# A change to a kernel

A Trainium2 kernel in Tile for eight cores. Each change is traced through the code before it is run; then its result is given, and at the end why.

## The inputs

From the reference program:

~~~python
kernel_name = 'mk_seq_postln_d1_jaxref_r4_1978d0'
~~~

The reference program's inputs, by name, type and shape, before any split over the cores:

~~~text
L0_attn_x: bfloat16 [4, 1024, 256]
L0_attn_Wq: bfloat16 [256, 256]
L0_attn_Wk: bfloat16 [256, 256]
L0_attn_Wv: bfloat16 [256, 256]
L0_attn_Wfc: bfloat16 [256, 256]
L0_ffn_router_weight: bfloat16 [32, 256]
L0_ffn_router_bias: bfloat16 [32]
L0_ffn_gate_w: bfloat16 [32, 128, 256]
L0_ffn_up_w: bfloat16 [32, 128, 256]
L0_ffn_down_w: bfloat16 [32, 256, 128]
L0_ffn_shared_gate_w: bfloat16 [256, 256]
L0_ffn_shared_up_w: bfloat16 [256, 256]
L0_ffn_shared_down_w: bfloat16 [256, 256]
~~~

## The kernel

This version passes the check below.

~~~python
import concourse.bass as bass
from concourse import mybir
from concourse.masks import make_identity
BF = mybir.dt.bfloat16
F32 = mybir.dt.float32
F16 = mybir.dt.float16
I32 = mybir.dt.int32
AF = mybir.ActivationFunctionType
OP = mybir.AluOpType
AX = mybir.AxisListType
def input_shard_spec():
    return {"L0_attn_x": (("core_a", "core_b"), "hbm", None)}
def layernorm(nc, sm, h, out, mag, tag):
    st = sm.tile([128, 4, 6], F32, name="st" + tag)
    mv = sm.tile([128, 4, 2], F32, name="mv" + tag)
    for j in range(4):
        nc.vector.bn_stats(out=st[:, j, :], in_=h(j))
    for j in range(4):
        nc.vector.bn_aggr(out=mv[:, j, :], in_=st[:, j, :])
    ve = sm.tile([128, 4], F32, name="ve" + tag)
    nc.vector.tensor_scalar(out=ve[:], in0=mv[:, :, 1], scalar1=1e-5, scalar2=None, op0=OP.add)
    rs = sm.tile([128, 4], F32, name="rs" + tag)
    nc.gpsimd.tensor_tensor(out=rs[:], in0=ve[:], in1=mag[:], op=OP.pow)
    nm = sm.tile([128, 4], F32, name="nm" + tag)
    nc.vector.scalar_tensor_tensor(out=nm[:], in0=mv[:, :, 0], scalar=-1.0, in1=rs[:], op0=OP.mult, op1=OP.mult)
    for j in range(4):
        if j % 2:
            nc.vector.tensor_scalar(out=out[:, j, :], in0=h(j), scalar1=mv[:, j, 0:1], scalar2=rs[:, j:j + 1],
                                    op0=OP.subtract, op1=OP.mult)
        else:
            nc.scalar.activation(out[:, j, :], h(j), AF.Identity, bias=nm[:, j:j + 1], scale=rs[:, j:j + 1])
def kernel(tc, ins, outs):
    nc = tc.nc
    out = outs[0]
    V, A, G, PE = nc.vector, nc.scalar, nc.gpsimd, nc.tensor
    x = ins["L0_attn_x"][:, :, :].rearrange("a b c -> (a b) c")
    gw = ins["L0_ffn_gate_w"][:, :, :].rearrange("e i h -> (e i) h")
    uw = ins["L0_ffn_up_w"][:, :, :].rearrange("e i h -> (e i) h")
    dw = ins["L0_ffn_down_w"][:, :, :].rearrange("e h i -> (e h) i")
    with tc.sbuf_pool(name="sb", bufs=1) as sb, tc.sbuf_pool(name="sm", bufs=1) as sm, \
            tc.tile_pool(name="dr", bufs=1, space=bass.MemoryType.DRAM) as dr, tc.sbuf_pool(name="wk", bufs=3) as wk:
        xp_ = sb.tile([128, 4, 256], BF, name="xp_")
        wq = sb.tile([128, 2, 256], BF, name="wq")
        wkk = sb.tile([128, 2, 256], BF, name="wkk")
        wv = sb.tile([128, 2, 256], BF, name="wv")
        rb1 = sm.tile([128, 32], BF, name="rb1")
        A.dma_start(out=xp_[:], in_=x.rearrange("(j p) c -> p j c", p=128))
        nc.sync.dma_start(out=wq[:], in_=ins["L0_attn_Wq"][:, :].rearrange("(b p) c -> p b c", p=128))
        A.dma_start(out=wkk[:], in_=ins["L0_attn_Wk"][:, :].rearrange("(b p) c -> p b c", p=128))
        nc.sync.dma_start(out=wv[:], in_=ins["L0_attn_Wv"][:, :].rearrange("(b p) c -> p b c", p=128))
        A.dma_start(out=rb1[:], in_=ins["L0_ffn_router_bias"][:].unsqueeze(0).to_broadcast([128, 32]))
        xT = sb.tile([128, 2, 512], BF, name="xT")
        WqkT = sb.tile([128, 2, 512], BF, name="WqkT")
        WvP = sb.tile([128, 2, 16, 2, 16], BF, name="WvP")
        WfT = sb.tile([128, 2, 256], BF, name="WfT")
        WrT = sb.tile([128, 2, 32], BF, name="WrT")
        sgT = sb.tile([128, 2, 256], BF, name="sgT")
        suT = sb.tile([128, 2, 256], BF, name="suT")
        sdT = sb.tile([128, 2, 256], BF, name="sdT")
        GT = sb.tile([128, 2, 4096], BF, name="GT")
        UT = sb.tile([128, 2, 4096], BF, name="UT")
        DT = sb.tile([128, 8192], BF, name="DT")
        tr = nc.sync.dma_start_transpose
        tr(out=WfT[:], in_=ins["L0_attn_Wfc"][:, :])
        tr(out=WrT[:], in_=ins["L0_ffn_router_weight"][:, :])
        tr(out=sgT[:], in_=ins["L0_ffn_shared_gate_w"][:, :])
        tr(out=suT[:], in_=ins["L0_ffn_shared_up_w"][:, :])
        tr(out=sdT[:], in_=ins["L0_ffn_shared_down_w"][:, :])
        for ck in range(8):
            r5 = slice(512 * ck, 512 * ck + 512)
            r10 = slice(1024 * ck, 1024 * ck + 1024)
            tr(out=GT[:, :, r5], in_=gw[r5, :])
            tr(out=UT[:, :, r5], in_=uw[r5, :])
            tr(out=DT[:, r10].unsqueeze(1), in_=dw[r10, :])
        idb = sb.tile([128, 128], BF, name="idb")
        make_identity(nc, idb[:])
        pi = sm.tile([128, 1], I32, name="pi")
        G.iota(pi[:], pattern=[[0, 1]], base=0, channel_multiplier=1)
        WfP = sb.tile([128, 2, 16, 256], BF, name="WfP")
        G.memset(WfP[:].rearrange("p a b c -> p (a b c)").bitcast(F32), 0.0)
        wz = sb.tile([128, 512], BF, name="wz")
        V.memset(wz[:], 0.0)
        mag = sm.tile([128, 4], F32, name="mag")
        V.memset(mag[:], -0.5)
        dum = sm.tile([128, 4], F32, name="dum")
        A.activation(dum[:], mag[:], AF.Exp)
        idh = sb.tile([128, 128], F16, name="idh")
        V.tensor_copy(idh[:], idb[:])
        pb = sm.tile([128, 2], I32, name="pb")
        V.tensor_single_scalar(out=pb[:, 0:1], in_=pi[:], scalar=1, op=OP.bitwise_and)
        V.tensor_single_scalar(out=pb[:, 1:2], in_=pi[:], scalar=16, op=OP.bitwise_and)
        mo = sm.tile([128, 2], F32, name="mo")
        ms = sm.tile([128, 2], F32, name="ms")
        V.tensor_copy(mo[:, 1:2], pb[:, 0:1])
        V.tensor_scalar(out=ms[:, 1:2], in0=pb[:, 1:2], scalar1=0.0625, scalar2=None, op0=OP.mult)
        V.tensor_scalar(out=mo[:, 0:1], in0=mo[:, 1:2], scalar1=-1.0, scalar2=1.0, op0=OP.mult, op1=OP.add)
        V.tensor_scalar(out=ms[:, 0:1], in0=ms[:, 1:2], scalar1=-1.0, scalar2=1.0, op0=OP.mult, op1=OP.add)
        wfd = dr.tile([256, 256], BF, name="wfd")
        G.dma_start(out=wfd[:, :].rearrange("(k p) o -> p k o", p=128), in_=WfT[:])
        for j in range(4):
            for s2 in range(2):
                G.dma_start(out=WfP[32 * j + 16 * s2:32 * j + 16 * s2 + 16, s2],
                            in_=wfd[:, :].rearrange("(h d) o -> d h o", d=16))
        Esel = sb.tile([32, 32, 128], F16, name="Esel")
        G.memset(Esel[:].rearrange("p a b -> p (a b)"), 1.0)
        G.affine_select(out=Esel[:], in_=Esel[:], pattern=[[-1, 32], [0, 128]], compare_op=OP.is_equal, fill=0.0,
                        base=0, channel_multiplier=1)
        ng = sm.tile([128, 32], I32, name="ng")
        G.iota(ng[:], pattern=[[1, 32]], base=0, channel_multiplier=0)
        nidx = sm.tile([128, 32], F32, name="nidx")
        G.tensor_scalar(out=nidx[:], in0=ng[:], scalar1=-1e-30, scalar2=None, op0=OP.mult)
        rb = sm.tile([128, 32], F32, name="rb")
        G.tensor_copy(rb[:], rb1[:])
        x1h = sb.tile([128, 4, 256], F16, name="x1h")
        x1T = sb.tile([128, 2, 512], F16, name="x1T")
        with tc.psum_pool(name="pa", bufs=1) as pa:
            def bank(shape, dt, name, b):
                return pa.tile(shape, dt, tag=name, name=name, offset=2048 * b)
            wm = bank([128, 512], F32, "wm", 3)
            for _ in range(10):
                PE.matmul(wm[:], lhsT=wz[:, 0:128], rhs=wz[:], start=True, stop=True)
            tp = [bank([128, 1024], BF, f"tp{i}", i) for i in range(3)]
            for j in range(4):
                for k in range(2):
                    PE.transpose(tp[0][:, 512 * k + 128 * j:512 * k + 128 * j + 128], xp_[:, j, 128 * k:128 * k + 128],
                                 idb[:])
            V.tensor_copy(xT[:].rearrange("p k r -> p (k r)"), tp[0][:])
            for w, o in ((wq, 0), (wkk, 256)):
                for b in range(2):
                    for k in range(2):
                        PE.transpose(tp[1][:, 512 * k + o + 128 * b:512 * k + o + 128 * b + 128],
                                     w[:, b, 128 * k:128 * k + 128], idb[:])
            A.copy(WqkT[:].rearrange("p k r -> p (k r)"), tp[1][:])
            for b in range(2):
                for k in range(2):
                    PE.transpose(tp[2][:, 256 * k + 128 * b:256 * k + 128 * b + 128], wv[:, b, 128 * k:128 * k + 128],
                                 idb[:])
            V.tensor_copy(WvP[:].rearrange("p k t o d -> p (k t) o d"),
                          tp[2][:, 0:512].rearrange("p (t d) -> p t d", d=16).unsqueeze(2).to_broadcast([128, 32, 2, 16]))
            xq = xT[:].rearrange("p k (q T) -> p k T q", T=4)
            qk = [bank([128, 512], F32, f"qk{T}", 4 + T) for T in range(4)]
            QKp = sb.tile([128, 4, 2, 16, 2, 16], F16, name="QKp")
            QKT = sb.tile([128, 4, 2, 32, 16], F16, name="QKT")
            K2 = sb.tile([128, 4, 16, 16], F16, name="K2")
            for T in range(4):
                for k in range(2):
                    PE.matmul(qk[T][:], lhsT=xq[:, k, T], rhs=WqkT[:, k, :], start=(k == 0), stop=(k == 1))
                for o in range(2):
                    dst = QKp[:, T, :, :, o, :].rearrange("p a h d -> p (a h) d")
                    src = qk[T][:].rearrange("p (n d) -> p n d", d=16)
                    if T == 0 and o == 1:
                        V.tensor_scalar(out=dst, in0=src, scalar1=mo[:, o:o + 1], scalar2=None, op0=OP.mult)
                    else:
                        A.activation(dst, src, AF.Copy, scale=mo[:, o:o + 1])
                V.transpose(QKT[:, T].rearrange("p a i h -> p a h i"), QKp[:, T].rearrange("p a h o d -> p a h (o d)"))
                if T % 2 == 1:
                    kv = QKT[:, T - 1:T + 1, 1].rearrange("p T (i o) h -> p T i o h", o=2)
                    V.tensor_tensor(out=K2[:, T - 1:T + 1], in0=kv[:, :, :, 0], in1=kv[:, :, :, 1], op=OP.add)
            vv = [bank([128, 4, 128], F32, f"vv{i}", i) for i in range(4)]
            VT = sb.tile([128, 64, 2, 16], F16, name="VT")
            V2 = sb.tile([128, 64, 32], F16, name="V2")
            xc = xT[:].rearrange("p k (b c n) -> p k c b n", c=4, n=16)
            for t in range(16):
                for k in range(2):
                    for c in range(4):
                        PE.matmul(vv[t // 4][32 * c:32 * c + 32, t % 4, :], lhsT=WvP[:, k, t].rearrange("p o d -> p (o d)"),
                                  rhs=xc[:, k, c], start=(k == 0), stop=(k == 1), tile_position=(0, 32 * c),
                                  skip_group_check=True)
                if t % 4 == 3:
                    src = vv[t // 4][:].rearrange("p t (j s n) -> p t j s n", s=2, n=16)
                    dst = VT[:].rearrange("p (j n) s t -> p t j s n", n=16)
                    for s2 in range(2):
                        A.activation(dst[:, t - 3:t + 1, :, s2], src[:, :, :, s2], AF.Copy, scale=ms[:, s2:s2 + 1])
            P = sb.tile([128, 2, 4, 8, 16], F16, name="P")
            Pn = sb.tile([128, 2, 4, 8, 16], F16, name="Pn")
            PT = sb.tile([128, 2, 4, 4, 32], F16, name="PT")
            at = sb.tile([128, 16, 4, 4, 4], F16, name="at")
            for hf in range(2):
                S = bank([128, 4, 512], F32, f"S{hf}", 4 - 4 * hf)
                for Tl in range(2):
                    T = 2 * hf + Tl
                    for sp in range(2):
                        for s2 in range(2):
                            for c in range(4):
                                for j in range(4):
                                    i = 16 * s2 + 4 * c + 2 * sp
                                    pj = slice(32 * j, 32 * j + 32)
                                    q = (Tl * 2 + sp) * 2 + s2
                                    PE.matmul(S[32 * c:32 * c + 32, j, 16 * q:16 * q + 16],
                                              lhsT=QKT[pj, T, 0, i:i + 2, :], rhs=K2[pj, T, i // 2, :],
                                              start=(q == 0), stop=False, tile_position=(32 * j, 32 * c),
                                              skip_group_check=True)
                Sv = S[:, :, 0:128].rearrange("p j (q t) -> p j q t", t=16)
                m = wk.tile([128, 4, 8], F16, tag="m", name="m")
                V.tensor_reduce(out=m[:], in_=Sv, axis=AX.X, op=OP.max, negate=True)
                for j in range(4):
                    PE.matmul(S[:, j, 0:128], lhsT=idh[:],
                              rhs=m[:, j].unsqueeze(2).to_broadcast([128, 8, 16]), start=False, stop=True,
                              skip_group_check=True)
                A.activation(P[:, hf], Sv, AF.Exp, scale=0.25)
                z = wk.tile([128, 4, 8], F32, tag="z", name="z")
                V.tensor_reduce(out=z[:], in_=P[:, hf], axis=AX.X, op=OP.add)
                rz = wk.tile([128, 4, 8], F32, tag="rz", name="rz")
                V.reciprocal(rz[:], z[:])
                V.tensor_tensor(out=Pn[:, hf], in0=P[:, hf], in1=rz[:].unsqueeze(3).to_broadcast([128, 4, 8, 16]),
                                op=OP.mult)
                V.transpose(PT[:, hf], Pn[:, hf].rearrange("p j (q s) t -> p j q (s t)", s=2))
                if hf == 0:
                    V.transpose(V2[:], VT[:].rearrange("p b s t -> p b (s t)"))
            A.activation(dum[:], P[:, 1, 0, 0, 0:4], AF.Silu)
            for hf in range(2):
                O = bank([128, 4, 512], F32, f"O{hf}", 4 - 4 * hf)
                for Tl in range(2):
                    T = 2 * hf + Tl
                    for sp in range(2):
                        for o in range(2):
                            for j in range(4):
                                for c in range(4):
                                    pc = slice(32 * c, 32 * c + 32)
                                    q = (Tl * 2 + sp) * 2 + o
                                    PE.matmul(O[32 * j:32 * j + 32, c, 16 * q:16 * q + 16],
                                              lhsT=V2[pc, j * 16 + sp * 8 + o * 4 + T, :],
                                              rhs=PT[pc, hf, j, Tl * 2 + sp, 16 * o:16 * o + 16],
                                              start=True, stop=True, tile_position=(32 * c, 32 * j),
                                              skip_group_check=True)
                    A.copy(at[:, :, :, :, T].rearrange("p h c n -> p c n h"),
                           O[:, :, 64 * Tl:64 * Tl + 64].rearrange("p c (n h) -> p c n h", h=16))
            F = [bank([128, 256], F32, f"F{j}", 4 + j) for j in range(4)]
            for j in range(4):
                for k in range(2):
                    PE.matmul(F[j][:, 128 * k:128 * k + 128], lhsT=xT[:, k, 128 * j:128 * j + 128], rhs=idb[:],
                              start=(k == 0), stop=False, skip_group_check=True)
            av = at[:].rearrange("p h c n T -> p h (c n T)")
            for h in range(16):
                for s2 in range(2):
                    for j in range(4):
                        pj = slice(32 * j, 32 * j + 32)
                        PE.matmul(F[j][64 * s2:64 * s2 + 64, :], lhsT=av[pj, h, :], rhs=WfP[pj, s2, h, :],
                                  start=False, stop=(h == 15), tile_position=(32 * j, 64 * s2), skip_group_check=True)
            layernorm(nc, sm, lambda j: F[j][:], x1h, mag, "a")
        wT = sb.tile([32, 512], F16, name="wT")
        with tc.psum_pool(name="pr", bufs=1) as pr:
            xp = pr.tile([128, 2, 512], F16, name="xp")
            for j in range(4):
                for k in range(2):
                    PE.transpose(xp[:, k, 128 * j:128 * j + 128], x1h[:, j, 128 * k:128 * k + 128], idh[:])
            A.copy(x1T[:, 0], xp[:, 0])
            V.tensor_copy(x1T[:, 1], xp[:, 1])
            L = pr.tile([128, 4, 32], F32, name="L")
            for j in range(4):
                for k in range(2):
                    PE.matmul(L[:, j, :], lhsT=x1T[:, k, 128 * j:128 * j + 128], rhs=WrT[:, k, :], start=(k == 0),
                              stop=(k == 1), skip_group_check=True)
            th = sm.tile([128, 4, 32], F32, name="th")
            A.activation(th[:], L[:], AF.Tanh, scale=0.5)
            sg = sm.tile([128, 4, 32], F32, name="sg")
            V.tensor_scalar(out=sg[:], in0=th[:], scalar1=0.5, scalar2=0.5, op0=OP.mult, op1=OP.add)
            sf = sm.tile([128, 4, 4, 8], F32, name="sf")
            sff = sf[:].rearrange("p j g e -> p j (g e)")
            V.tensor_tensor(out=sff, in0=sg[:], in1=rb[:].unsqueeze(1).to_broadcast([128, 4, 32]), op=OP.add)
            g8 = sm.tile([128, 4, 4, 8], F32, name="g8")
            for j in range(4):
                for g in range(4):
                    V.max(out=g8[:, j, g, :], in_=sf[:, j, g, :])
            gs = sm.tile([128, 4, 4], F32, name="gs")
            V.tensor_tensor(out=gs[:], in0=g8[:, :, :, 0], in1=g8[:, :, :, 1], op=OP.add)
            lo = sm.tile([128, 4, 2], F32, name="lo")
            hi = sm.tile([128, 4, 2], F32, name="hi")
            V.tensor_tensor(out=lo[:], in0=gs[:, :, 0:2], in1=gs[:, :, 2:4], op=OP.min)
            V.tensor_tensor(out=hi[:], in0=gs[:, :, 0:2], in1=gs[:, :, 2:4], op=OP.max)
            t1 = sm.tile([128, 4], F32, name="t1")
            t2 = sm.tile([128, 4], F32, name="t2")
            V.tensor_tensor(out=t1[:], in0=lo[:, :, 0], in1=lo[:, :, 1], op=OP.max)
            V.tensor_tensor(out=t2[:], in0=hi[:, :, 0], in1=hi[:, :, 1], op=OP.min)
            V.tensor_tensor(out=t1[:], in0=t1[:], in1=t2[:], op=OP.max)
            gm = sm.tile([128, 4, 4], F32, name="gm")
            V.tensor_tensor(out=gm[:], in0=gs[:], in1=t1[:].unsqueeze(2).to_broadcast([128, 4, 4]), op=OP.is_ge)
            tm = sm.tile([128, 4, 4, 8], F32, name="tm")
            tmf = tm[:].rearrange("p j g e -> p j (g e)")
            V.tensor_tensor(out=tm[:], in0=sf[:], in1=gm[:].unsqueeze(3).to_broadcast([128, 4, 4, 8]), op=OP.mult)
            V.tensor_tensor(out=tmf, in0=tmf, in1=nidx[:].unsqueeze(1).to_broadcast([128, 4, 32]), op=OP.add)
            m8 = sm.tile([128, 4, 8], F32, name="m8")
            for j in range(4):
                V.max(out=m8[:, j, :], in_=tmf[:, j, :])
            w = sm.tile([128, 4, 32], F32, name="w")
            V.tensor_tensor(out=w[:], in0=tmf, in1=m8[:, :, 3:4].to_broadcast([128, 4, 32]), op=OP.is_ge)
            V.tensor_tensor(out=w[:], in0=w[:], in1=sg[:], op=OP.mult)
            ws = sm.tile([128, 4], F32, name="ws")
            V.tensor_reduce(out=ws[:], in_=w[:], axis=AX.X, op=OP.add)
            V.tensor_scalar(out=ws[:], in0=ws[:], scalar1=1e-20, scalar2=0.4, op0=OP.add, op1=OP.mult)
            V.reciprocal(ws[:], ws[:])
            w16 = sm.tile([128, 4, 32], F16, name="w16")
            V.tensor_tensor(out=w16[:], in0=w[:], in1=ws[:].unsqueeze(2).to_broadcast([128, 4, 32]), op=OP.mult)
            wp = pr.tile([32, 512], F16, name="wp")
            for j in range(4):
                PE.transpose(wp[:, 128 * j:128 * j + 128], w16[:, j, :], idh[:])
            V.tensor_copy(wT[:], wp[:])
        ob = sb.tile([128, 4, 256], BF, name="ob")
        with tc.psum_pool(name="pm", bufs=2) as pm, tc.psum_pool(name="py", bufs=1) as py:
            y = py.tile([128, 4, 256], F32, name="y")
            def glu(gl, ul, e):
                g = pm.tile([128, 512], F32, tag="g", name="g")
                u = pm.tile([128, 512], F32, tag="u", name="u")
                for k in range(2):
                    PE.matmul(g[:], lhsT=gl(k), rhs=x1T[:, k], start=(k == 0), stop=(k == 1))
                for k in range(2):
                    PE.matmul(u[:], lhsT=ul(k), rhs=x1T[:, k], start=(k == 0), stop=(k == 1))
                sl = wk.tile([128, 512], F16, tag="sl", name="sl")
                A.activation(sl[:], g[:], AF.Silu)
                hd = wk.tile([128, 512], F16, tag="hd", name="hd")
                V.tensor_tensor(out=hd[:], in0=sl[:], in1=u[:], op=OP.mult)
                if e is None:
                    return hd
                wb = pm.tile([128, 512], F32, tag="wb", name="wb")
                PE.matmul(wb[:], lhsT=Esel[:, e, :], rhs=wT[:], start=True, stop=True)
                hw = wk.tile([128, 512], F16, tag="hw", name="hw")
                V.tensor_tensor(out=hw[:], in0=hd[:], in1=wb[:], op=OP.mult)
                return hw
            def down(hw, rhs, last):
                for j in range(4):
                    PE.matmul(y[:, j, :], lhsT=hw[:, 128 * j:128 * j + 128], rhs=rhs, start=False,
                              stop=last, skip_group_check=True)
            for j in range(4):
                PE.matmul(y[:, j, :], lhsT=idh[:], rhs=x1h[:, j, :], start=(j % 2 == 0), stop=False,
                          skip_group_check=True)
            prev = None
            items = [("s", k) for k in range(2)] + [("e", e) for e in range(32)]
            for n, (kind, i) in enumerate(items):
                cs = slice(128 * i, 128 * i + 128)
                if kind == "s":
                    hw = glu(lambda k: sgT[:, k, cs], lambda k: suT[:, k, cs], None)
                    rhs = sdT[:, i, :]
                else:
                    hw = glu(lambda k: GT[:, k, cs], lambda k: UT[:, k, cs], i)
                    rhs = DT[:, 256 * i:256 * i + 256]
                if prev is not None:
                    down(prev[0], prev[1], False)
                prev = (hw, rhs)
            down(prev[0], prev[1], True)
            layernorm(nc, sm, lambda j: y[:, j, :], ob, mag, "b")
        tc.no_sync_barrier()
        every = sb.tile([128, 8, 1024], BF, name="every")
        with tc.collective(replica_groups=[list(range(8))], shared_outs=[every[:]], sems=1) as cc:
            (recv,) = cc.sems
            cc.remote_dma_broadcast_einops(every[:], ob[:].rearrange("p j c -> p (j c)"), remote_sem=recv,
                                           repeat="R p f -> S p R f")
            cc.wait_inc(recv, 16, acquire=[every[:]])
        of = out[:, :, :].rearrange("a b c -> (a b) c").rearrange("(r p) c -> p r c", p=128)
        ev = every[:].rearrange("p r (j c) -> p (r j) c", j=4)
        for n in range(4):
            eng = nc.sync if n % 2 == 0 else nc.scalar
            eng.dma_start(out=of[:, 8 * n:8 * n + 8], in_=ev[:, 8 * n:8 * n + 8])
~~~

## The check

Each version is built for the chip and then run in the instruction-level simulator with its race detector on. The run must end, and the outputs must be finite and agree with the reference within bounds. A version can fail by a data race, a semaphore race, a deadlock, NaN or inf, wrong values, a read of memory that it has not written, or a refusal by the build. The simulator fills memory that was never written with NaN and refuses most reads of bytes that still belong to an earlier tile. Tile gives a tile its slot at its first write; tiles of one tag take their slots in the order in which the code first writes them, while other ready work may be reordered; a deadlock over slots is found when the kernel is built. The race detector takes semaphore waits and drains, with what follows from them, as order. Queue order serves between TensorE's matmuls and transposes, except in the row-tile case below; on another engine it does not order a compute instruction's write after an earlier compute instruction's read, whatever the distance. It also counts as data races, when nothing orders them, two engines on one PSUM bank and 32-partition quadrant, reads included; two matmuls from different row tiles of one tiling mode into one bank and quadrant; and two Pool instructions in which different Q7 cores both read or both write the same 16 partitions, the cores being counted from each operand's start partition. A wait on an engine's compute instruction covers its earlier compute instructions. Most reads of SBUF or PSUM bytes last written under another tensor's name are refused, padding included.

## Change 1, to the kernel above

~~~diff
--- before.py
+++ after.py
@@ -101,14 +101,20 @@
             for s2 in range(2):
                 G.dma_start(out=WfP[32 * j + 16 * s2:32 * j + 16 * s2 + 16, s2],
                             in_=wfd[:, :].rearrange("(h d) o -> d h o", d=16))
-        Esel = sb.tile([32, 32, 128], F16, name="Esel")
-        G.memset(Esel[:].rearrange("p a b -> p (a b)"), 1.0)
-        G.affine_select(out=Esel[:], in_=Esel[:], pattern=[[-1, 32], [0, 128]], compare_op=OP.is_equal, fill=0.0,
-                        base=0, channel_multiplier=1)
         ng = sm.tile([128, 32], I32, name="ng")
         G.iota(ng[:], pattern=[[1, 32]], base=0, channel_multiplier=0)
         nidx = sm.tile([128, 32], F32, name="nidx")
         G.tensor_scalar(out=nidx[:], in0=ng[:], scalar1=-1e-30, scalar2=None, op0=OP.mult)
+        io32 = sm.tile([32, 32], F32, name="io32")
+        G.tensor_copy(io32[:], ng[0:32, :])
+        ecol = sm.tile([32, 1], F16, name="ecol")
+        G.tensor_copy(ecol[:], pi[0:32, :])
+        tri = sm.tile([32, 32], F16, name="tri")
+        G.memset(tri[:], 1.0)
+        G.affine_select(out=tri[:], in_=tri[:], pattern=[[1, 32]], compare_op=OP.is_gt, fill=0.0, base=0,
+                        channel_multiplier=-1)
+        on1 = sm.tile([128, 1], F16, name="on1")
+        G.memset(on1[:], 1.0)
         rb = sm.tile([128, 32], F32, name="rb")
         G.tensor_copy(rb[:], rb1[:])
         x1h = sb.tile([128, 4, 256], F16, name="x1h")
@@ -117,7 +123,7 @@
             def bank(shape, dt, name, b):
                 return pa.tile(shape, dt, tag=name, name=name, offset=2048 * b)
             wm = bank([128, 512], F32, "wm", 3)
-            for _ in range(10):
+            for _ in range(6):
                 PE.matmul(wm[:], lhsT=wz[:, 0:128], rhs=wz[:], start=True, stop=True)
             tp = [bank([128, 1024], BF, f"tp{i}", i) for i in range(3)]
             for j in range(4):
@@ -130,7 +136,8 @@
                     for k in range(2):
                         PE.transpose(tp[1][:, 512 * k + o + 128 * b:512 * k + o + 128 * b + 128],
                                      w[:, b, 128 * k:128 * k + 128], idb[:])
-            A.copy(WqkT[:].rearrange("p k r -> p (k r)"), tp[1][:])
+            A.copy(WqkT[:, 0], tp[1][:, 0:512])
+            V.tensor_copy(WqkT[:, 1], tp[1][:, 512:1024])
             for b in range(2):
                 for k in range(2):
                     PE.transpose(tp[2][:, 256 * k + 128 * b:256 * k + 128 * b + 128], wv[:, b, 128 * k:128 * k + 128],
@@ -142,20 +149,21 @@
             QKp = sb.tile([128, 4, 2, 16, 2, 16], F16, name="QKp")
             QKT = sb.tile([128, 4, 2, 32, 16], F16, name="QKT")
             K2 = sb.tile([128, 4, 16, 16], F16, name="K2")
-            for T in range(4):
-                for k in range(2):
-                    PE.matmul(qk[T][:], lhsT=xq[:, k, T], rhs=WqkT[:, k, :], start=(k == 0), stop=(k == 1))
-                for o in range(2):
-                    dst = QKp[:, T, :, :, o, :].rearrange("p a h d -> p (a h) d")
-                    src = qk[T][:].rearrange("p (n d) -> p n d", d=16)
-                    if T == 0 and o == 1:
-                        V.tensor_scalar(out=dst, in0=src, scalar1=mo[:, o:o + 1], scalar2=None, op0=OP.mult)
-                    else:
-                        A.activation(dst, src, AF.Copy, scale=mo[:, o:o + 1])
-                V.transpose(QKT[:, T].rearrange("p a i h -> p a h i"), QKp[:, T].rearrange("p a h o d -> p a h (o d)"))
-                if T % 2 == 1:
-                    kv = QKT[:, T - 1:T + 1, 1].rearrange("p T (i o) h -> p T i o h", o=2)
-                    V.tensor_tensor(out=K2[:, T - 1:T + 1], in0=kv[:, :, :, 0], in1=kv[:, :, :, 1], op=OP.add)
+            with tc.manual_schedule(engines={mybir.EngineType.DVE}):
+                for T in range(4):
+                    for k in range(2):
+                        PE.matmul(qk[T][:], lhsT=xq[:, k, T], rhs=WqkT[:, k, :], start=(k == 0), stop=(k == 1))
+                    for o in range(2):
+                        dst = QKp[:, T, :, :, o, :].rearrange("p a h d -> p (a h) d")
+                        src = qk[T][:].rearrange("p (n d) -> p n d", d=16)
+                        if T == 0 and o == 1:
+                            V.tensor_scalar(out=dst, in0=src, scalar1=mo[:, o:o + 1], scalar2=None, op0=OP.mult)
+                        else:
+                            A.activation(dst, src, AF.Copy, scale=mo[:, o:o + 1])
+                    V.transpose(QKT[:, T].rearrange("p a i h -> p a h i"), QKp[:, T].rearrange("p a h o d -> p a h (o d)"))
+                    if T % 2 == 1:
+                        kv = QKT[:, T - 1:T + 1, 1].rearrange("p T (i o) h -> p T i o h", o=2)
+                        V.tensor_tensor(out=K2[:, T - 1:T + 1], in0=kv[:, :, :, 0], in1=kv[:, :, :, 1], op=OP.add)
             vv = [bank([128, 4, 128], F32, f"vv{i}", i) for i in range(4)]
             VT = sb.tile([128, 64, 2, 16], F16, name="VT")
             V2 = sb.tile([128, 64, 32], F16, name="V2")
@@ -231,28 +239,53 @@
                     PE.matmul(F[j][:, 128 * k:128 * k + 128], lhsT=xT[:, k, 128 * j:128 * j + 128], rhs=idb[:],
                               start=(k == 0), stop=False, skip_group_check=True)
             av = at[:].rearrange("p h c n T -> p h (c n T)")
-            for h in range(16):
-                for s2 in range(2):
-                    for j in range(4):
-                        pj = slice(32 * j, 32 * j + 32)
-                        PE.matmul(F[j][64 * s2:64 * s2 + 64, :], lhsT=av[pj, h, :], rhs=WfP[pj, s2, h, :],
-                                  start=False, stop=(h == 15), tile_position=(32 * j, 64 * s2), skip_group_check=True)
+            with tc.manual_schedule(engines={mybir.EngineType.PE}):
+                for h in range(16):
+                    for s2 in range(2):
+                        for j in range(4):
+                            pj = slice(32 * j, 32 * j + 32)
+                            PE.matmul(F[j][64 * s2:64 * s2 + 64, :], lhsT=av[pj, h, :], rhs=WfP[pj, s2, h, :],
+                                      start=False, stop=(h == 15), tile_position=(32 * j, 64 * s2), skip_group_check=True)
             layernorm(nc, sm, lambda j: F[j][:], x1h, mag, "a")
-        wT = sb.tile([32, 512], F16, name="wT")
-        with tc.psum_pool(name="pr", bufs=1) as pr:
-            xp = pr.tile([128, 2, 512], F16, name="xp")
+            y = bank([128, 4, 256], F32, "y", 4)
+            xp = bank([128, 2, 512], F16, "xp", 0)
             for j in range(4):
                 for k in range(2):
                     PE.transpose(xp[:, k, 128 * j:128 * j + 128], x1h[:, j, 128 * k:128 * k + 128], idh[:])
             A.copy(x1T[:, 0], xp[:, 0])
             V.tensor_copy(x1T[:, 1], xp[:, 1])
-            L = pr.tile([128, 4, 32], F32, name="L")
+            L = bank([128, 4, 32], F32, "L", 1)
             for j in range(4):
                 for k in range(2):
                     PE.matmul(L[:, j, :], lhsT=x1T[:, k, 128 * j:128 * j + 128], rhs=WrT[:, k, :], start=(k == 0),
                               stop=(k == 1), skip_group_check=True)
             th = sm.tile([128, 4, 32], F32, name="th")
             A.activation(th[:], L[:], AF.Tanh, scale=0.5)
+            for j in range(4):
+                PE.matmul(y[:, j, :], lhsT=idh[:], rhs=x1h[:, j, :], start=(j % 2 == 0), stop=False,
+                          skip_group_check=True)
+            def glu(n, gl, ul, d=""):
+                g = bank([128, 512], F32, f"g{n}", 2 + n % 2)
+                u = bank([128, 512], F32, f"u{n}", 6 + n % 2)
+                for k in range(2):
+                    PE.matmul(g[:], lhsT=gl(k), rhs=x1T[:, k], start=(k == 0), stop=(k == 1))
+                for k in range(2):
+                    PE.matmul(u[:], lhsT=ul(k), rhs=x1T[:, k], start=(k == 0), stop=(k == 1))
+                sl = wk.tile([128, 512], F16, tag="sl" + d, name="sl")
+                A.activation(sl[:], g[:], AF.Silu)
+                hd = wk.tile([128, 512], F16, tag="hd" + d, name="hd")
+                V.tensor_tensor(out=hd[:], in0=sl[:], in1=u[:], op=OP.mult)
+                return hd
+            def down(hw, rhs, last=False):
+                for j in range(4):
+                    PE.matmul(y[:, j, :], lhsT=hw[:, 128 * j:128 * j + 128], rhs=rhs, start=False,
+                              stop=last, skip_group_check=True)
+            sh = []
+            for n in range(2):
+                cs = slice(128 * n, 128 * n + 128)
+                sh.append(glu(n, lambda k: sgT[:, k, cs], lambda k: suT[:, k, cs]))
+            for n in range(2):
+                down(sh[n], sdT[:, n, :])
             sg = sm.tile([128, 4, 32], F32, name="sg")
             V.tensor_scalar(out=sg[:], in0=th[:], scalar1=0.5, scalar2=0.5, op0=OP.mult, op1=OP.add)
             sf = sm.tile([128, 4, 4, 8], F32, name="sf")
@@ -282,61 +315,80 @@
             m8 = sm.tile([128, 4, 8], F32, name="m8")
             for j in range(4):
                 V.max(out=m8[:, j, :], in_=tmf[:, j, :])
+            sel = sm.tile([128, 4, 32], F16, name="sel")
+            V.tensor_tensor(out=sel[:], in0=tmf, in1=m8[:, :, 3:4].to_broadcast([128, 4, 32]), op=OP.is_ge)
+            cl = bank([32, 64], F32, "cl", 1)
+            for j in range(4):
+                PE.matmul(cl[:, 0:1], lhsT=sel[:, j, :], rhs=on1[:], start=(j == 0), stop=(j == 3),
+                          skip_group_check=True)
+            act = sm.tile([32, 1], F16, name="act")
+            V.tensor_scalar(out=act[:], in0=cl[:, 0:1], scalar1=0.5, scalar2=None, op0=OP.is_gt)
+            actf = sm.tile([32, 1], F32, name="actf")
+            V.tensor_scalar(out=actf[:], in0=cl[:, 0:1], scalar1=0.5, scalar2=None, op0=OP.is_gt)
+            PE.matmul(cl[:, 2:3], lhsT=tri[:], rhs=act[:], start=True, stop=True, skip_group_check=True)
+            pos = sm.tile([32, 1], F32, name="pos")
+            V.tensor_copy(pos[:], cl[:, 2:3])
+            oh = sm.tile([32, 33], F16, name="oh")
+            V.tensor_scalar(out=oh[:, 0:32], in0=io32[:], scalar1=pos[:, 0:1], scalar2=actf[:, 0:1], op0=OP.is_equal,
+                            op1=OP.mult)
+            PE.matmul(cl[0:1, 4:36], lhsT=ecol[:], rhs=oh[:, 0:32], start=True, stop=True, skip_group_check=True)
+            PE.matmul(cl[0:1, 36:37], lhsT=act[:], rhs=on1[0:32, :], start=True, stop=True, skip_group_check=True)
+            lst = sm.tile([1, 33], I32, name="lst")
+            V.tensor_copy(lst[:], cl[0:1, 4:37])
             w = sm.tile([128, 4, 32], F32, name="w")
-            V.tensor_tensor(out=w[:], in0=tmf, in1=m8[:, :, 3:4].to_broadcast([128, 4, 32]), op=OP.is_ge)
-            V.tensor_tensor(out=w[:], in0=w[:], in1=sg[:], op=OP.mult)
+            V.tensor_tensor(out=w[:], in0=sel[:], in1=sg[:], op=OP.mult)
             ws = sm.tile([128, 4], F32, name="ws")
             V.tensor_reduce(out=ws[:], in_=w[:], axis=AX.X, op=OP.add)
             V.tensor_scalar(out=ws[:], in0=ws[:], scalar1=1e-20, scalar2=0.4, op0=OP.add, op1=OP.mult)
             V.reciprocal(ws[:], ws[:])
             w16 = sm.tile([128, 4, 32], F16, name="w16")
             V.tensor_tensor(out=w16[:], in0=w[:], in1=ws[:].unsqueeze(2).to_broadcast([128, 4, 32]), op=OP.mult)
-            wp = pr.tile([32, 512], F16, name="wp")
+            wp = bank([32, 512], F16, "wp", 0)
             for j in range(4):
                 PE.transpose(wp[:, 128 * j:128 * j + 128], w16[:, j, :], idh[:])
+            wT = sb.tile([32, 512], F16, name="wT")
             V.tensor_copy(wT[:], wp[:])
-        ob = sb.tile([128, 4, 256], BF, name="ob")
-        with tc.psum_pool(name="pm", bufs=2) as pm, tc.psum_pool(name="py", bufs=1) as py:
-            y = py.tile([128, 4, 256], F32, name="y")
-            def glu(gl, ul, e):
-                g = pm.tile([128, 512], F32, tag="g", name="g")
-                u = pm.tile([128, 512], F32, tag="u", name="u")
-                for k in range(2):
-                    PE.matmul(g[:], lhsT=gl(k), rhs=x1T[:, k], start=(k == 0), stop=(k == 1))
-                for k in range(2):
-                    PE.matmul(u[:], lhsT=ul(k), rhs=x1T[:, k], start=(k == 0), stop=(k == 1))
-                sl = wk.tile([128, 512], F16, tag="sl", name="sl")
-                A.activation(sl[:], g[:], AF.Silu)
-                hd = wk.tile([128, 512], F16, tag="hd", name="hd")
-                V.tensor_tensor(out=hd[:], in0=sl[:], in1=u[:], op=OP.mult)
-                if e is None:
-                    return hd
-                wb = pm.tile([128, 512], F32, tag="wb", name="wb")
-                PE.matmul(wb[:], lhsT=Esel[:, e, :], rhs=wT[:], start=True, stop=True)
-                hw = wk.tile([128, 512], F16, tag="hw", name="hw")
-                V.tensor_tensor(out=hw[:], in0=hd[:], in1=wb[:], op=OP.mult)
-                return hw
-            def down(hw, rhs, last):
-                for j in range(4):
-                    PE.matmul(y[:, j, :], lhsT=hw[:, 128 * j:128 * j + 128], rhs=rhs, start=False,
-                              stop=last, skip_group_check=True)
-            for j in range(4):
-                PE.matmul(y[:, j, :], lhsT=idh[:], rhs=x1h[:, j, :], start=(j % 2 == 0), stop=False,
-                          skip_group_check=True)
-            prev = None
-            items = [("s", k) for k in range(2)] + [("e", e) for e in range(32)]
-            for n, (kind, i) in enumerate(items):
-                cs = slice(128 * i, 128 * i + 128)
-                if kind == "s":
-                    hw = glu(lambda k: sgT[:, k, cs], lambda k: suT[:, k, cs], None)
-                    rhs = sdT[:, i, :]
+            wl = bank([32, 512], F32, "wl", 0)
+            PE.matmul(wl[:], lhsT=oh[:, 0:32], rhs=wT[:], start=True, stop=True)
+            wls = sb.tile([32, 512], F16, name="wls")
+            V.tensor_copy(wls[:], wl[:])
+            wld = dr.tile([32, 512], F16, name="wld")
+            nc.sync.dma_start(out=wld[:, :], in_=wls[:])
+            wbs = sb.tile([128, 28, 512], F16, name="wbs")
+            for c in range(7):
+                nc.sync.dma_start(out=wbs[:, 4 * c:4 * c + 4, :],
+                                  in_=wld[4 * c + 4:4 * c + 8, :].unsqueeze(0).to_broadcast([128, 4, 512]))
+            cnt = nc.values_load(lst[0:1, 32:33], min_val=0, max_val=32)
+            GTv = GT[:].rearrange("p k (e i) -> p k e i", i=128)
+            UTv = UT[:].rearrange("p k (e i) -> p k e i", i=128)
+            DTv = DT[:].rearrange("p (e h) -> p e h", h=256)
+            def expert(i, d):
+                ev = PE.value_load(lst[0:1, i:i + 1], min_val=0, max_val=31)
+                e = bass.ds(ev, 1)
+                hd = glu(i, lambda k: GTv[:, k, e, :], lambda k: UTv[:, k, e, :], d)
+                hw = wk.tile([128, 512], F16, tag="hw" + d, name="hw")
+                if i < 4:
+                    wb = bank([128, 512], F32, f"wb{i}", i % 2)
+                    PE.matmul(wb[:], lhsT=oh[:, i:i + 1].to_broadcast([32, 128]), rhs=wT[:], start=True, stop=True)
+                    V.tensor_tensor(out=hw[:], in0=hd[:], in1=wb[:], op=OP.mult)
                 else:
-                    hw = glu(lambda k: GT[:, k, cs], lambda k: UT[:, k, cs], i)
-                    rhs = DT[:, 256 * i:256 * i + 256]
-                if prev is not None:
-                    down(prev[0], prev[1], False)
-                prev = (hw, rhs)
-            down(prev[0], prev[1], True)
+                    V.tensor_tensor(out=hw[:], in0=hd[:], in1=wbs[:, i - 4, :], op=OP.mult)
+                return hw, DTv[:, e, :]
+            def run(i0, i1, prev):
+                for i in range(i0, i1):
+                    cur = expert(i, str(max(0, i0 - 12) // 4))
+                    if prev is not None:
+                        down(*prev)
+                    prev = cur
+                if i1 == 32:
+                    down(*prev)
+                    return
+                with tc.If(cnt > i1) as cmp:
+                    run(i1, i1 + 4, prev)
+                with cmp.Else():
+                    down(*prev)
+            run(0, 16, None)
+            ob = sb.tile([128, 4, 256], BF, name="ob")
             layernorm(nc, sm, lambda j: y[:, j, :], ob, mag, "b")
         tc.no_sync_barrier()
         every = sb.tile([128, 8, 1024], BF, name="every")
~~~

### Trace

1. Hunks in order.
- Setup: `Esel` (8 KiB) goes. `io32`, `ecol`, `tri` and `on1` come, all written by Pool.
- Warm-up matmuls on `wm` drop from 10 to 6.
- The `WqkT` copy is split between ScalarE and VectorE, both reading `tp[1]` in bank 1.
- The T loop is put under a manual DVE order, and the `F` loop under a manual PE order.
- Pools `pr`, `pm` and `py` go. `y` sits in banks 4-5, `xp`/`wp`/`wl` in 0, `L`/`cl` in 1, `g{n}` in 2-3, `u{n}` in 6-7, and `wb{i}` in 0-1.
- The shared expert moves ahead of routing.
- Routing builds `sel`, `act`, `pos`, `oh` and `lst`.
- `wls`, `wld` and `wbs` carry broadcast weights.
- The expert loop uses registers, 16 unconditional trips and nested `tc.If` groups of 4.

2. Pool constants. `tri` keeps 1.0 where `-p + i > 0`, that is i > p. `io32[e, i]` is i, from `ng`. `ecol[e]` is e, from `pi`, and is at most 31, exact in fp16. Each Pool operand is in SBUF and starts at partition 0, so a core reads and writes only its own partitions. `on1` is written on all 128 partitions, and both readers, `on1[:]` and `on1[0:32, :]`, lie inside it. Nothing is left unwritten.

3. Does the split copy collide? `A.copy(WqkT[:, 0], tp[1][:, 0:512])` and `V.tensor_copy(WqkT[:, 1], tp[1][:, 512:1024])` read one 2 KiB bank. The Trainium skill, PSUM page, says that two engines reading one bank and quadrant at once also collide. Both reads are of one tensor, and Tile orders any two-engine pair on one bank of a tensor. The copies are therefore serial, and the suspicion closes there. The halves cover all 1024 columns.

4. Manual DVE order. T=0: the `tensor_scalar` needs `qk[0]`, then the transpose needs it and ScalarE's o=0 copy. T=1: the transpose, then the `K2[:, 0:2]` add. T=3: the same, with `K2[:, 2:4]`. Every producer is earlier in the code or on PE/ScalarE, which wait for nothing later on DVE. No cycle forms. The PE order over `F[j]` follows the code's own order, and row tile j writes only bank 4+j, so no two row tiles share a bank.

5. PSUM placement. `y` is 4096 bytes, banks 4 and 5. It replaces `F0` and `F1`, whose last readers are in layernorm "a"; `x1h`, which the first `y` matmul needs, comes out of that layernorm. `start=(j % 2 == 0)` clears bank 4 at j=0 and bank 5 at j=2; j=1 and j=3 find clear bits and overwrite. All later `down` calls add. `u0`/`u1` take banks 6/7 after `F2`/`F3`. `g0`/`g1` take 2/3. `wp`, `wl` and `wb0` follow `xp` in bank 0; `cl` and `wb1` follow `L` in bank 1. Tiles of different names in a bank wait for the earlier tile's release, with consumers earlier in the code. No slot needs a later reader to free it.

6. `stop` is now never true on `y`, since `last=False` is the only value used. Is that a fault? The Trainium skill, PSUM page, says `last_mm` has no observable effect and that a synchronised read inside a group is allowed. The `y` matmuls also carry `skip_group_check=True`. Closed.

7. Routing in `cl`. The four `sel` matmuls sum counts over 512 rows into column 0. `act` and `actf` threshold it at 0.5. The `tri` matmul needs `act` only; does it race `actf` reading column 0? Both touch tensor `cl` in one bank, so Tile makes PE wait for `actf`. Column 2 with `start=True` clears bits, not data, and column 0 is already consumed. `pos[e]` is the number of active experts below e. `oh[e, i]` is 1 when i equals `pos[e]` and e is active. Columns 4-35 receive expert ids and column 36 the count; `lst` copies exactly 4:37, all written. `oh[:, 32]` is never written and never read.

8. Inactive entries. If the count is 11, `oh[:, 11]` is zero, so `lst` gives expert 0 and `wl` row 11 is zero. The trip adds zero to `y`. With count 16, `cnt > 16` is false and Else runs the last `down`. With 17, trips 16-19 run. With 32, `cnt > 28` holds, trips 28-31 run and `i1 == 32` drains `prev`. Each executed trip gets exactly one `down` on each path. Values agree with the dense sum: an unselected expert has weight zero in every row.

9. Weight rows. For i=0..3, `oh[:, i:i+1]` broadcast selects a `wT` row across 128 outputs. For i=4, `wbs[:, 0, :]` comes from `wld[4]`; for i=31, `wbs[:, 27, :]` from `wld[31]`. The seven DMAs cover 28 rows. `wld` is a tracked DRAM tile, so the store is waited on before the loads, as the skill's DMA page requires. Fp16 rounding there is repeated on values already fp16.

10. Dynamic operands. `GTv[:, k, e, :]` is [128,1,128] and `DTv[:, e, :]` is [128,1,256]; ids 0..31 stay within 4096 and 8192 columns. PE loads the register from `lst`, partition 0, and nested branches reuse registers loaded outside. Tags `sl0..4`, `hd0..4` and `hw0..4` separate the branch levels, so no branch waits for a slot freed in the other one.

11. Space. `sb` tiles add to about 166.6 KiB, with `wbs` 28 and `every` 16. `wk` would be 960 B for m, z and rz, 6 KiB shared and 45 KiB for five tag groups, about 51.9 KiB; `sm` is about 5216 B. In bytes, 170624 + 53184 + 5216 = 229024, against 229376 physical and about 208 KiB after the DMA scratch. If every tag held its own bytes for the whole kernel, this would exceed the usable 208 KiB.

12. Does every tag hold its bytes that long? `psum_pool` clearly does not sum tags: the old `pa` already had more than 16 KiB of names. The rule for `sbuf_pool` is not in the printed lines. If dead tiles are reused, `QKp`, `QKT`, `VT`, `V2`, `WfP` and the attention weights (over 40 KiB) are finished before `wbs` and the later groups are written. The space question stays open rather than decided.

13. Weighing. Ordering, values and coverage all close. The riskiest new access is the `tri` matmul in `cl` beside `actf`'s read, closed by same-tensor bank ordering. The remaining danger is a refusal for SBUF space, which depends on a pool rule not printed; registers for the unrolled `value_load` calls are a smaller one. A pass is the forecast, with a refusal as the main alternative.

Verdict before the run: it passes the check (chance of passing: 63 in 100).

### Result

The version was refused by the build.

~~~text
ValueError: Not enough space for pool "wk" with 51.9375 kb per partition, max_allocated=0 in MemoryType.SB. There was 35.65625 kb per partition left
Pool allocated at kernel.py:49
~~~

## Trying a fix

Step 11 found it: pool "wk" needs 51.9375 KiB, the message leaves 35.65625, and the per-level tags on `bufs=3` set it off. A repair must save 16.28125 KiB. `bufs=2` gives 34.625 and keeps `wbs` and the separate level tags; no loop holds three tiles of one tag.

~~~diff
--- before.py
+++ after.py
@@ -39,5 +39,5 @@
     dw = ins["L0_ffn_down_w"][:, :, :].rearrange("e h i -> (e h) i")
     with tc.sbuf_pool(name="sb", bufs=1) as sb, tc.sbuf_pool(name="sm", bufs=1) as sm, \
-            tc.tile_pool(name="dr", bufs=1, space=bass.MemoryType.DRAM) as dr, tc.sbuf_pool(name="wk", bufs=3) as wk:
+            tc.tile_pool(name="dr", bufs=1, space=bass.MemoryType.DRAM) as dr, tc.sbuf_pool(name="wk", bufs=2) as wk:
         xp_ = sb.tile([128, 4, 256], BF, name="xp_")
         wq = sb.tile([128, 2, 256], BF, name="wq")
~~~

The pool falls by a third to 34.625 KiB, 1.03125 below what is left. `sh` holds two `hd` tiles, and `down(*prev)` for trip i precedes trip i + 2, so two `hw` slots suffice and no slot cycle forms. The halves of `m`, `z` and `rz` need two. The space error may have hidden a refusal of the nested `tc.If` arms or of the many `value_load` registers, which is the main remaining risk. Chance of passing: 77 in 100.

The patched version passed the check.

The run confirms that the space shortage is gone and that two slots deadlock nowhere; the patched version was not run on a chip. It cures the fault and gives up the third slot of every `wk` tag, and with it some freedom to overlap. Two wordings were off. "set it off" names the level tags alone, but they would have fit without `wbs`. "need two" is false: one slot of `m`, `z` or `rz` would do.

## Why change 1 failed

The rule that decides, borne out by the refusal, is that every tag of a pool without offsets holds its bytes times `bufs` for the pool's whole life, finished tiles included. Before the change `wk` had one group of `sl`, `hd` and `hw`, 10176 bytes with `m`, `z` and `rz`, and there was no `wbs`, so the pools fitted.

On a chip. The build refuses this version, so no program exists and nothing reaches a chip.

The trace in hindsight. Step 12 went wrong. Step 11 had already formed 229024 bytes and named the limit of about 208 KiB, about 16,200 too many, and its `wk` and `sb` sums were exact. Step 12 then set this aside with "`psum_pool` clearly does not sum tags: the old `pa` already had more than 16 KiB of names".

That comparison fails on the printed code: `bank` passes `offset=2048 * b`, so the names in `pa` overlap because the kernel places them by hand. No `sb`, `sm` or `wk` tile has an offset, and finished tiles such as `QKp` give nothing back while `sb` is open.

Step 11's `sm` of 5216 was also low by 480 bytes, because it left out the padding of each tile to 32 bytes per partition. The smaller worry in step 13, registers for the unrolled `value_load` calls, is no fault: the patched version passed with those lines unchanged.

To carry over. When a change gives tags per-branch suffixes or adds a large tile, add up every tag times `bufs` over all open SBUF pools, padded, against the 208 KiB usable. Tiles of different tags can share bytes by an explicit offset or by a pool that is closed first.
